# A change to a kernel

A Trainium2 kernel in Tile for eight cores. Each change is traced through the code before it is run; then its result is given, and at the end why.

## The inputs

From the reference program:

~~~python
kernel_name = 'mk_adaln_d1_jaxref_r4_f38356'
_drawn_inputs = setup_float32
def setup_float32(seed: int=0):
    np.random.seed(seed)
    _w = jnp.asarray
    def _L0_attn_setup():
        import jax, jax.numpy as jnp
        import numpy as np
        HEADS = 16
        DIM_HEAD = 64
        SCALE = DIM_HEAD ** (-0.5)
        key = jax.random.key(0)
        k1, k2, k3 = jax.random.split(key, 3)
        B, N, D = (4, 1024, 256)
        inner = HEADS * DIM_HEAD
        x = jax.random.normal(k1, (B, N, D), dtype=jnp.float32)
        w_qkv = jax.random.normal(k2, (D, 3 * inner), dtype=jnp.float32) * D ** (-0.5)
        w_out = jax.random.normal(k3, (inner, D), dtype=jnp.float32) * inner ** (-0.5)
        b_out = jnp.zeros((D,), dtype=jnp.float32)
        return {'x': x, 'w_qkv': w_qkv, 'w_out': w_out, 'b_out': b_out}
    _L0_attn_in = _L0_attn_setup()
    def _L0_ffn_setup():
        import jax, jax.numpy as jnp
        import numpy as np
        B, S, F, E, K = (4, 256, 256, 8, 2)
        H = 4 * F
        key = jax.random.key(0)
        ks = jax.random.split(key, 7)
        def xavier(k, shape):
            fan_in, fan_out = (shape[-2], shape[-1])
            scale = jnp.sqrt(6.0 / (fan_in + fan_out))
            return jax.random.uniform(k, shape, jnp.float32, -scale, scale)
        return {'x': jax.random.normal(ks[0], (B, S, F), jnp.float32), 'Wg': xavier(ks[1], (F, E)), 'bg': jnp.zeros((E,), jnp.float32), 'W1': xavier(ks[2], (E, F, H)), 'b1': jnp.zeros((E, H), jnp.float32), 'W2': xavier(ks[3], (E, H, F)), 'b2': jnp.zeros((E, F), jnp.float32)}
    _L0_ffn_in = _L0_ffn_setup()
    _L0_c = _w((lambda *s: np.random.randn(*s).astype(np.float32) * 0.05)(1, 256))
    _L0_wmod = _w((lambda *s: np.random.randn(*s).astype(np.float32) * 0.05)(256, 6 * 256) * 256 ** (-0.5))
    _d = {'L0_attn_x': _L0_attn_in['x'], 'L0_attn_w_qkv': _L0_attn_in['w_qkv'], 'L0_attn_w_out': _L0_attn_in['w_out'], 'L0_attn_b_out': _L0_attn_in['b_out'], 'L0_ffn_Wg': _L0_ffn_in['Wg'], 'L0_ffn_bg': _L0_ffn_in['bg'], 'L0_ffn_W1': _L0_ffn_in['W1'], 'L0_ffn_b1': _L0_ffn_in['b1'], 'L0_ffn_W2': _L0_ffn_in['W2'], 'L0_ffn_b2': _L0_ffn_in['b2'], 'L0_c': _L0_c, 'L0_wmod': _L0_wmod}
    _x0 = _d['L0_attn_x']
    _d['L0_attn_x'] = jax.random.normal(jax.random.fold_in(jax.random.key(0), 1), (1, 4096, 256), dtype=_x0.dtype)
    del _x0
    return _d
def setup_float32(seed=0):
    import zlib
    import numpy as np
    out = dict(_drawn_inputs(seed))
    spreads = {'L0_attn_b_out': (0.0, 0.32),
     'L0_ffn_bg': (0.0, 0.504),
     'L0_ffn_b1': (0.0, 0.512),
     'L0_ffn_b2': (0.0, 0.417)}
    factors = {}
    for name, (base, spread) in spreads.items():
        noise = np.random.default_rng([zlib.crc32(name.encode()), seed]).standard_normal(out[name].shape)
        drawn = base * np.exp(spread * noise) if base else spread * noise
        out[name] = jnp.asarray(drawn.astype(out[name].dtype))
    for name, factor in factors.items():
        out[name] = (out[name] * factor).astype(out[name].dtype)
    return out
def setup_inputs():
    return {k: jnp.asarray(v).astype(jnp.bfloat16) for k, v in setup_float32(0).items()}
~~~

## The kernel

This version passes the check below.

~~~python
import concourse.bass as bass
import concourse.mybir as mybir
from contextlib import ExitStack
from concourse.replica_groups import get_cc_xor_peer_info
BF = mybir.dt.bfloat16
F16 = mybir.dt.float16
F32 = mybir.dt.float32
I32 = mybir.dt.int32
ALU = mybir.AluOpType
ACT = mybir.ActivationFunctionType
AX = mybir.AxisListType
ET = mybir.EngineType
ALL = [list(range(8))]
NE = 8
def input_shard_spec():
    return {"L0_attn_x": (None, ("core_a", "core_b", "hbm"), None)}
def kernel(tc, ins, outs):
    nc = tc.nc
    V, S, T, G, SY = nc.vector, nc.scalar, nc.tensor, nc.gpsimd, nc.sync
    x, wqkv, wout, bout = (ins["L0_attn_x"], ins["L0_attn_w_qkv"], ins["L0_attn_w_out"], ins["L0_attn_b_out"])
    Wg, bg, W1, b1, W2, b2 = (ins["L0_ffn_" + k] for k in ("Wg", "bg", "W1", "b1", "W2", "b2"))
    cvec, wmod = ins["L0_c"], ins["L0_wmod"]
    out = outs[0]
    es = ExitStack()
    with es:
        P1 = es.enter_context(tc.sbuf_pool(name="const", bufs=1))
        es2 = ExitStack()
        E1 = es2.enter_context(tc.sbuf_pool(name="early", bufs=1))
        E2 = es2.enter_context(tc.sbuf_pool(name="earlyw", bufs=5))
        def sb(shape, dt, name):
            return P1.tile(shape, dt, name=name)
        def eb(shape, dt, name):
            return E1.tile(shape, dt, name=name)
        x_sb = eb([128, 4, 256], BF, "x_sb")
        x_r = x[0].rearrange("(c p) d -> p c d", p=128)
        SY.dma_start(out=x_sb[:, 0:2], in_=x_r[:, 0:2])
        S.dma_start(out=x_sb[:, 2:4], in_=x_r[:, 2:4])
        c_sb = eb([2, 128], BF, "c_sb")
        SY.dma_start(out=c_sb[:], in_=cvec[0].rearrange("(k p) -> k p", p=128))
        wm = eb([128, 2, 1536], BF, "wm")
        wm_r = wmod[:, :].rearrange("(k p) c -> p k c", p=128)
        SY.dma_start(out=wm[:, :, 0:768], in_=wm_r[:, :, 0:768])
        wq_r = wqkv[:, :].rearrange("(k p) c -> p k c", p=128)
        wqk = [[eb([128, 2, 512], BF, f"w{'qk'[i]}{h}") for h in range(2)] for i in range(2)]
        def load_qk(h):
            for i in range(2):
                SY.dma_start(out=wqk[i][h][:], in_=wq_r[:, :, i * 1024 + h * 512:i * 1024 + (h + 1) * 512])
        load_qk(0)
        SY.dma_start(out=wm[:, :, 768:1536], in_=wm_r[:, :, 768:1536])
        load_qk(1)
        bo = eb([128, 256], BF, "bo")
        SY.dma_start(out=bo[:], in_=bout[:].rearrange("(o d) -> o d", o=1).to_broadcast([128, 256]))
        wg = eb([128, 2, 8], BF, "wg")
        SY.dma_start(out=wg[:], in_=Wg[:, :].rearrange("(k p) e -> p k e", p=128))
        bgt = eb([1, 8], BF, "bgt")
        SY.dma_start(out=bgt[:], in_=bg[:].rearrange("(o d) -> o d", o=1))
        b1r = eb([64, 128], BF, "b1r")
        SY.dma_start(out=b1r[:], in_=b1[:, :].rearrange("e (c p) -> (e c) p", p=128))
        b2t = eb([8, 256], BF, "b2t")
        SY.dma_start(out=b2t[:], in_=b2[:, :])
        wv = eb([128, 2, 1024], BF, "wv")
        SY.dma_start(out=wv[:], in_=wq_r[:, :, 2048:3072])
        wo = eb([128, 8, 256], BF, "wo")
        SY.dma_start(out=wo[:], in_=wout[:, :].rearrange("(j p) c -> p j c", p=128))
        w1 = [sb([128, 2, 1024], BF, f"w1_{e}") for e in range(8)]
        w2 = [sb([128, 8, 256], BF, f"w2_{e}") for e in range(8)]
        def load_expert(e):
            return [SY.dma_start(out=w1[e][:], in_=W1[e].rearrange("(k p) h -> p k h", p=128)),
                    SY.dma_start(out=w2[e][:], in_=W2[e].rearrange("(k p) f -> p k f", p=128))]
        load_expert(0)
        Ye = [sb([128, 2, 512], BF, f"Ye{e}") for e in range(4)]
        ident = sb([128, 128], BF, "ident")
        G.memset(ident[:], 0.0)
        G.affine_select(out=ident[:], in_=ident[:], compare_op=ALU.not_equal, fill=1.0, base=0,
                        pattern=[[-1, 128]], channel_multiplier=1)
        onesq = sb([128, 128], BF, "onesq")
        V.memset(onesq[:], 1.0)
        wide = sb([128, 512], BF, "wide")
        V.memset(wide[:], 1.0)
        avg = sb([128, 128], BF, "avg")
        V.memset(avg[:], 1.0 / 256.0)
        eps = sb([128, 1], F32, "eps")
        V.memset(eps[:], 1e-5)
        tri = sb([128, 128], BF, "tri")
        G.affine_select(out=tri[:], in_=onesq[:], compare_op=ALU.is_gt, fill=0.0, base=0, pattern=[[1, 128]], channel_multiplier=-1)
        ones8 = sb([128, 8], F32, "ones8")
        V.memset(ones8[:], 1.0)
        tg = sb([128, 4, 2, 2], F32, "tg")
        G.iota(tg[:, :, :, 0], pattern=[[128, 4], [0, 2]], base=0, channel_multiplier=1, allow_small_or_imprecise_dtypes=True)
        iota8 = sb([128, 8], F32, "iota8")
        G.iota(iota8[:], pattern=[[1, 8]], base=0, channel_multiplier=0, allow_small_or_imprecise_dtypes=True)
        iotaf = sb([128, 1024], F16, "iotaf")
        G.iota(iotaf[:], pattern=[[1, 1024]], base=0, channel_multiplier=0, allow_small_or_imprecise_dtypes=True)
        cbd = eb([128, 8, 128], BF, "cbd")
        G.memset(cbd[:], 0.0)
        def rstd_of(mv, n, tile):
            lv = E2.tile([128, n], F32, name="lv")
            S.activation(out=lv[:], in_=mv, func=ACT.Ln, bias=eps[:, 0:1])
            S.activation(out=tile[:], in_=lv[:], func=ACT.Exp, scale=-0.5)
        PA = es2.enter_context(tc.psum_pool(name="psA", bufs=1))
        def bank(tag, dt=F32, bufs=1, name=None):
            return PA.tile([128, 512 if dt is F32 else 1024], dt, name=name or ("b_" + tag), tag=tag, bufs=bufs)
        def mod_cols(pm, js):
            for i, j in enumerate(js):
                for k in range(2):
                    T.matmul(pm[:, i:i + 1], lhsT=wm[:, k, j * 128:(j + 1) * 128], rhs=sc[:, k:k + 1], start=(k == 0), stop=(k == 1))
        def spin(n, tag, bufs=1):
            pd = bank(tag, bufs=bufs, name="spin")
            for _ in range(n):
                T.matmul(pd[:], lhsT=onesq[:], rhs=wide[:], start=True, stop=True)
        sg = eb([128, 2], F32, "sg")
        sc = eb([128, 2], BF, "sc")
        scb = eb([128, 2, 128], BF, "scb")
        modT = eb([128, 4], F32, "modT")
        st = eb([128, 4, 6], F32, "st1")
        mv = eb([128, 4, 2], F32, "mv1")
        r1 = eb([128, 4], F32, "r1")
        xh = eb([128, 4, 256], BF, "xh")
        hT = [eb([128, 512], BF, f"hT{k}") for k in range(2)]
        def front():
            spin(4, "u")
            S.preload_act_table_set("natural_log_exp_and_others")
            ps = bank("t", BF)
            T.transpose(ps[:, 0:2], c_sb[:], ident[0:2, 0:2])
            S.activation(out=sg[:], in_=ps[:, 0:2], func=ACT.Exp, scale=-1.0)
            spin(4, "u")
            for c in range(4):
                V.bn_stats(out=st[:, c, :], in_=x_sb[:, c, :])
                if c == 1:
                    V.tensor_scalar(out=sg[:], in0=sg[:], scalar1=1.0, scalar2=None, op0=ALU.add)
                if c == 2:
                    V.reciprocal(out=sg[:], in_=sg[:])
            V.tensor_tensor(out=sc[:], in0=ps[:, 0:2], in1=sg[:], op=ALU.mult)
            for c in range(4):
                V.bn_aggr(out=mv[:, c, :], in_=st[:, c, :])
            rstd_of(mv[:, :, 1], 4, r1)
            pm = bank("c", bufs=2, name="pm")
            mod_cols(pm, range(4))
            ga_rows(0)
            ga_rows(1)
            V.tensor_copy(out=modT[:, 0:2], in_=pm[:, 0:2])
            V.tensor_scalar(out=modT[:, 2:4], in0=pm[:, 2:4], scalar1=1.0, scalar2=None, op0=ALU.add)
            spin(2, "u")
            for c in range(4):
                V.tensor_scalar(out=xh[:, c, :], in0=x_sb[:, c, :], scalar1=mv[:, c, 0:1], scalar2=r1[:, c:c + 1],
                                op0=ALU.subtract, op1=ALU.mult)
            ga_rows(2)
            ga_rows(3)
            for i in range(2):
                pth = bank("tu"[i], BF, name="pth")
                for c in range(2):
                    for k in range(2):
                        T.transpose(pth[:, k * 256 + c * 128:k * 256 + (c + 1) * 128], xh[:, 2 * i + c, k * 128:(k + 1) * 128], ident[:])
                spin(2, "c", 2)
                for k in range(2):
                    dst, src = hT[k][:, i * 256:(i + 1) * 256], pth[:, k * 256:(k + 1) * 256]
                    if i:
                        V.tensor_scalar(out=dst, in0=src, scalar1=modT[:, 2 + k:3 + k], scalar2=modT[:, k:k + 1], op0=ALU.mult, op1=ALU.add)
                    else:
                        S.activation(out=dst, in_=src, func=ACT.Identity, scale=modT[:, 2 + k:3 + k], bias=modT[:, k:k + 1])
        JS = [range(0, 4), range(4, 6), range(6, 8)]
        qs = eb([128, 8, 8], F32, "qs")
        qr = eb([128, 8, 8], F32, "qr")
        eq, qn, ek = {}, {}, {}
        pctx = {}
        pay = [eb([128, 64 * len(js)], BF, f"pay{g}") for g, js in enumerate(JS)]
        allc = [eb([128, 8, 64 * len(js)], BF, f"allc{g}") for g, js in enumerate(JS)]
        bad = eb([128, 3], F32, "bad")
        SETS = (slice(0, 4), slice(4, 6), slice(6, 8))
        def project(i, w):
            pq = bank("mm", bufs=4, name="pqk")
            if i < 4:
                for k in range(2):
                    T.matmul(pq[:], lhsT=hT[k][:, i * 128:(i + 1) * 128], rhs=wqk[w][0][:, k, :], start=(k == 0), stop=(k == 1))
            else:
                g, p = divmod(i - 4, 2)
                for cc_ in range(2):
                    c = 2 * p + cc_
                    for k in range(2):
                        T.matmul(pq[:, cc_ * 256:(cc_ + 1) * 256], lhsT=hT[k][:, c * 128:(c + 1) * 128], rhs=wqk[w][1][:, k, g * 256:(g + 1) * 256],
                                 start=(k == 0), stop=(k == 1))
            e = E2.tile([128, 8, 64], BF, name=("eq", "ek")[w])
            S.activation(out=e[:].rearrange("p s d -> p (s d)"), in_=pq[:], func=ACT.Exp, scale=(0.125, 1.0)[w])
            (eq, ek)[w][i] = e
        def q_sum(i):
            V.tensor_reduce(out=qs[:, i], in_=eq[i][:], axis=AX.X, op=ALU.add)
            V.reciprocal(out=qr[:, i], in_=qs[:, i])
            qn[i] = E2.tile([128, 8, 64], BF, name="q_n")
        def q_scale(i, eng, a=0, b=8):
            eng.tensor_tensor(out=qn[i][:, a:b], in0=eq[i][:, a:b], in1=qr[:, i, a:b].unsqueeze(2).to_broadcast([128, b - a, 64]), op=ALU.mult)
        def context(g, c):
            i, o = (c, 0) if g == 0 else (2 + 2 * g + c // 2, (c % 2) * 4)
            if c == 0:
                pctx[g] = bank("c", bufs=2, name=f"pctx{g}")
            for j in range(len(JS[g])):
                for r in range(2):
                    T.matmul(pctx[g][64 * r:64 * r + 64, j * 64:(j + 1) * 64], lhsT=ek[i][:, o + 2 * j + r, :],
                             rhs=qn[i][:, o + 2 * j + r, :], start=(c == 0 and j == 0), stop=(c == 3), skip_group_check=True)
        def range_mark(g):
            smin = E2.tile([128, 1], F32, name="smin")
            V.tensor_reduce(out=smin[:], in_=qs[:, SETS[g]], axis=AX.XY, op=ALU.min)
            V.tensor_scalar(out=bad[:, g:g + 1], in0=smin[:], scalar1=1e-25, scalar2=1e30, op0=ALU.is_lt, op1=ALU.mult)
        def payload(g, cc):
            S.activation(out=pay[g][:], in_=pctx[g][:, 0:64 * len(JS[g])], func=ACT.Identity, bias=bad[:, g:g + 1])
            cc.remote_dma_broadcast_einops(allc[g][:], pay[g][:], remote_sem=cc.sems[g], repeat="R p f -> S p R f")
        wvT = eb([128, 8, 256], BF, "wvT")
        g_sb = eb([128, 8, 256], BF, "g_sb")
        m_sb = eb([128, 2, 256], BF, "m_sb")
        ga = eb([128, 256], F32, "ga")
        wog = eb([128, 8, 256], BF, "wog")
        bog = eb([128, 256], BF, "bog")
        live = {}
        def g_part(g, pg):
            js = JS[g]
            for i, j in enumerate(js):
                T.matmul(pg[i // 2][:, (i % 2) * 256:(i % 2 + 1) * 256], lhsT=cbd[:, j, :], rhs=wog[:, j, :], start=True, stop=True)
            for b in range(len(pg)):
                j0 = js[0] + 2 * b
                if g == 2:
                    S.activation(out=g_sb[:, j0, :], in_=pg[b][:, 0:256], func=ACT.Copy)
                    V.tensor_copy(out=g_sb[:, j0 + 1, :], in_=pg[b][:, 256:512])
                else:
                    S.activation(out=g_sb[:, j0:j0 + 2, :].rearrange("p j c -> p (j c)"), in_=pg[b][:], func=ACT.Copy)
        def m_js(js):
            pM = live["pM"]
            for j in js:
                for k in range(2):
                    T.matmul(pM[:, k * 256:(k + 1) * 256], lhsT=wvT[:, j, k * 128:(k + 1) * 128], rhs=g_sb[:, j, :],
                             start=(j == 0 and k == 0), stop=(j == 7), skip_group_check=True)
        def x1_first():
            pa = live["pa"]
            for c in range(4):
                T.matmul(pa[c // 2][:, (c % 2) * 256:(c % 2 + 1) * 256], lhsT=ident[:], rhs=x_sb[:, c, :], start=(c % 2 == 0), stop=False, skip_group_check=True)
        def x1_first_t():
            px = live["px"]
            for f in range(2):
                for c in range(4):
                    T.matmul(px[f][:, c * 128:(c + 1) * 128], lhsT=x_sb[:, c, f * 128:(f + 1) * 128], rhs=ident[:], start=(c == 0), stop=False, skip_group_check=True)
        def x1_last():
            pa, px, pM = live["pa"], live["px"], live["pM"]
            for k in range(2):
                S.activation(out=m_sb[:, k, :], in_=pM[:, k * 256:(k + 1) * 256], func=ACT.Copy)
            x1_first()
            x1_first_t()
            for c in range(4):
                for k in range(2):
                    T.matmul(pa[c // 2][:, (c % 2) * 256:(c % 2 + 1) * 256], lhsT=hT[k][:, c * 128:(c + 1) * 128], rhs=m_sb[:, k, :],
                             start=False, stop=(k == 1), skip_group_check=True)
            for f in range(2):
                for k in range(2):
                    T.matmul(px[f][:], lhsT=m_sb[:, k, f * 128:(f + 1) * 128], rhs=hT[k][:], start=False, stop=(k == 1), skip_group_check=True)
        DI = mybir.DependencyInfo
        DC, DR = mybir.DependencyClass, mybir.DependencyReason
        SYNC, NS = DI(DC.Sync, DR.DATA), DI(DC.NoSync, DR.DATA)
        ok = eb([128, 8], F32, "ok")
        ok2 = eb([128, 8], F32, "ok2")
        ks = eb([128, 8], F32, "ks")
        okc = eb([128, 1], BF, "okc")
        kr = eb([128, 8], F32, "kr")
        def normalize(g, src3):
            s0, n = slice(JS[g][0], JS[g][-1] + 1), len(JS[g])
            i = V.tensor_reduce(out=ks[:, s0], in_=src3, axis=AX.X, op=ALU.add)
            if g == 2:
                V.tensor_scalar(out=ok[:], in0=ks[:], scalar1=1e-25, scalar2=None, op0=ALU.is_ge)
            V.reciprocal(out=kr[:, s0], in_=ks[:, s0])
            if g == 2:
                V.scalar_tensor_tensor(out=ok2[:], in0=ks[:], scalar=1e25, in1=ok[:], op0=ALU.is_le, op1=ALU.mult)
            for lo in (0, 64):
                V.tensor_tensor(out=cbd[lo:lo + 64, s0, lo:lo + 64], in0=src3[lo:lo + 64],
                                in1=kr[lo:lo + 64, s0].unsqueeze(2).to_broadcast([64, n, 64]), op=ALU.mult)
                if g == 2 and lo == 0:
                    with nc.allow_low_precision("sums of at most eight ones"):
                        V.tensor_reduce(out=okc[:], in_=ok2[:], axis=AX.X, op=ALU.add)
            return i
        def total(g):
            pcs = bank("c", bufs=2, name="pcs")
            n = 64 * len(JS[g])
            for r in range(8):
                T.matmul(pcs[:, 0:n], lhsT=ident[:], rhs=allc[g][:, r, :], start=(r == 0), stop=(r == 7))
            return pcs[:, 0:n].rearrange("p (j d) -> p j d", d=64)
        flg = eb([1, 1], I32, "flg")
        modB = sb([128, 4], F32, "modB")
        gbc = sb([128, 2], F32, "gbc")
        wgm = eb([128, 2, 8], BF, "wgm")
        wgc = eb([128, 2, 8], BF, "wgc")
        sbb = eb([128, 2, 128], BF, "sbb")
        bgb = eb([128, 8], F32, "bgb")
        b1T = sb([128, 64], F32, "b1T")
        b2g = sb([128, 2, 8], F32, "b2g")
        ptv = {}
        def wv_transpose(h):
            ptv[h] = bank("tu"[h], BF, name="ptv")
            for jj in range(4):
                for k in range(2):
                    j = 4 * h + jj
                    T.transpose(ptv[h][:, jj * 256 + k * 128:jj * 256 + (k + 1) * 128], wv[:, k, j * 128:(j + 1) * 128], ident[:])
        def wv_copy(h):
            S.activation(out=wvT[:, 4 * h:4 * h + 4, :].rearrange("p j d -> p (j d)"), in_=ptv[h][:], func=ACT.Copy)
        gr = eb([128, 256], F32, "gr")
        gs = eb([128, 256], F32, "gs")
        def ga_rows(step):
            if step == 0:
                for k in range(2):
                    G.tensor_copy(out=scb[:, k, :], in_=sc[:, k:k + 1].to_broadcast([128, 128]))
            if step == 1:
                pg = bank("t", name="pga")
                for k in range(2):
                    T.matmul(pg[:, 0:256], lhsT=scb[:, k, :], rhs=wm[:, k, 512:768], start=(k == 0), stop=(k == 1))
                S.activation(out=gr[:], in_=pg[:, 0:256], func=ACT.Copy)
            if step == 2:
                V.tensor_scalar(out=gs[:], in0=gr[:], scalar1=0.0, scalar2=-0.5, op0=ALU.is_ge, op1=ALU.add)
            if step == 3:
                V.scalar_tensor_tensor(out=gr[:], in0=gr[:], scalar=4.0, in1=gs[:], op0=ALU.mult, op1=ALU.mult)
            if step == 4:
                V.scalar_tensor_tensor(out=ga[:], in0=gr[:], scalar=0.5, in1=gs[:], op0=ALU.max, op1=ALU.mult)
                G.tensor_tensor(out=bog[:], in0=bo[:], in1=ga[:], op=ALU.mult)
        def add_bog():
            V.tensor_tensor(out=x_sb[:], in0=x_sb[:], in1=bog[:].unsqueeze(1).to_broadcast([128, 4, 256]), op=ALU.add)
        def scale_wo(eng, a, b):
            eng.tensor_tensor(out=wog[:, a:b, :], in0=wo[:, a:b, :], in1=ga[:].unsqueeze(1).to_broadcast([128, b - a, 256]), op=ALU.mult)
        pmod = {}
        def second_mod_a():
            pm2 = pmod["pm2"] = bank("u", name="pm2")
            mod_cols(pm2, (6, 7, 8, 9, 10, 11))
        gsg = eb([128, 2], F32, "gsg")
        gmg = eb([128, 2], F32, "gmg")
        def second_mod_v(step):
            pm2 = pmod["pm2"]
            if step == 0:
                V.tensor_copy(out=modB[:, 0:2], in_=pm2[:, 0:2])
                V.tensor_scalar(out=modB[:, 2:4], in0=pm2[:, 2:4], scalar1=1.0, scalar2=None, op0=ALU.add)
                V.tensor_scalar(out=gsg[:], in0=pm2[:, 4:6], scalar1=0.0, scalar2=-0.5, op0=ALU.is_ge, op1=ALU.add)
            else:
                V.scalar_tensor_tensor(out=gmg[:], in0=pm2[:, 4:6], scalar=4.0, in1=gsg[:], op0=ALU.mult, op1=ALU.mult)
                V.scalar_tensor_tensor(out=gbc[:], in0=gmg[:], scalar=0.5, in1=gsg[:], op0=ALU.max, op1=ALU.mult)
        def second_mod_b():
            for k in range(2):
                G.tensor_scalar(out=wgm[:, k, :], in0=wg[:, k, :], scalar1=modB[:, 2 + k:3 + k], scalar2=None, op0=ALU.mult)
                G.tensor_copy(out=sbb[:, k, :], in_=modB[:, k:k + 1].to_broadcast([128, 128]))
        def second_mod_c():
            pb = bank("c", bufs=2, name="pbg")
            for k in range(2):
                T.matmul(pb[:, 8:16], lhsT=avg[:], rhs=wgm[:, k, :], start=(k == 0), stop=(k == 1))
            for k in range(2):
                T.matmul(pb[:, 0:8], lhsT=sbb[:, k, :], rhs=wg[:, k, :], start=(k == 0), stop=False)
            T.matmul(pb[:, 0:8], lhsT=wide[0:1, 0:128], rhs=bgt[:], start=False, stop=True)
            V.tensor_copy(out=bgb[:], in_=pb[:, 0:8])
            V.tensor_tensor(out=wgc[:], in0=wgm[:], in1=pb[:, 8:16].unsqueeze(1).to_broadcast([128, 2, 8]), op=ALU.subtract)
        def biases():
            pb1 = bank("t", BF, name="pb1")
            T.transpose(pb1[:, 0:64], b1r[:], ident[0:64, 0:64])
            for f in range(2):
                T.transpose(pb1[:, 64 + 8 * f:72 + 8 * f], b2t[:, f * 128:(f + 1) * 128], ident[0:8, 0:8])
            S.activation(out=b1T[:], in_=pb1[:, 0:64], func=ACT.Copy)
            for f in range(2):
                S.activation(out=b2g[:, f, :], in_=pb1[:, 64 + 8 * f:72 + 8 * f], func=ACT.Copy, scale=gbc[:, f:f + 1])
        MAN = {ET.PE, ET.Activation, ET.DVE}
        FRONT = {ET.PE, ET.Activation, ET.DVE, ET.Pool}
        with tc.collective(replica_groups=ALL, shared_outs=[a[:] for a in allc], sems=3) as cc:
            with tc.manual_schedule(engines=FRONT):
                front()
                ga_rows(4)
                for i in range(3):
                    project(i, 0)
                    q_sum(i)
                    q_scale(i, G)
                    project(i, 1)
                    if i == 0:
                        second_mod_a()
                    else:
                        second_mod_v(i - 1)
                project(3, 0)
                q_sum(3)
                q_scale(3, G)
                project(3, 1)
                range_mark(0)
                project(4, 0)
                q_sum(4)
                q_scale(4, G)
                project(5, 0)
                project(4, 1)
                project(5, 1)
                for c in range(4):
                    context(0, c)
                payload(0, cc)
                q_sum(5)
                q_scale(5, G)
                range_mark(1)
                scale_wo(V, 6, 8)
                project(6, 0)
                q_sum(6)
                q_scale(6, G)
                project(7, 0)
                q_sum(7)
                q_scale(7, V)
                range_mark(2)
                project(6, 1)
                project(7, 1)
                for c in range(4):
                    context(1, c)
                scale_wo(G, 0, 2)
                payload(1, cc)
                cc.wait_inc(cc.sems[0], 16, acquire=[allc[0][:]])
                pcs0 = total(0)
                for c in range(4):
                    context(2, c)
                payload(2, cc)
                scale_wo(G, 2, 4)
                second_mod_b()
                for e in range(4):
                    G.memset(Ye[e][:], 0.0)
                for h in range(2):
                    wv_transpose(h)
                    wv_copy(h)
                normalize(0, pcs0)
                scale_wo(V, 4, 6)
                cc.wait_inc(cc.sems[1], 16, acquire=[allc[1][:]])
                pcs1 = total(1)
                normalize(1, pcs1)
                pg1, pg2 = [bank("mm", bufs=4, name=f"pg{i}") for i in (1, 2)]
                live["pa"] = [bank("mm", bufs=4, name=f"pa{i}") for i in range(2)]
                live["pM"] = bank("u", name="pM")
                pg0 = [bank("t", name="pg"), bank("c", bufs=2, name="pg")]
                g_part(0, pg0)
                cc.wait_inc(cc.sems[2], 16, acquire=[allc[2][:]])
                pcs2 = total(2)
                arrived = normalize(2, pcs2)
                g_part(1, [pg1])
                biases()
                m_js((0, 1))
                pf = bank("t", name="pf")
                T.matmul(pf[0:1, 0:1], lhsT=okc[:], rhs=onesq[:, 0:1], start=True, stop=True)
                V.tensor_scalar(out=flg[:], in0=pf[0:1, 0:1], scalar1=1023.5, scalar2=None, op0=ALU.is_lt)
                g_part(2, [pg2])
                add_bog()
                m_js((2, 3))
                second_mod_c()
                m_js((4, 5, 6, 7))
                live["px"] = [bank("mm", bufs=4, name=f"px{i}") for i in range(2)]
        for e in range(1, 8):
            for d in load_expert(e):
                tc.add_manual_dep(d.ins, arrived.ins.name, SYNC, reason="after the exchange")
        unsafe = nc.values_load(flg[0:1, 0:1], min_val=0, max_val=1, skip_runtime_bounds_check_because="a comparison gives 0 or 1")
        with tc.If(unsafe > 0):
            with tc.sbuf_pool(name="fb", bufs=1) as FB:
                qf = FB.tile([128, 4, 1024], BF, name="qf")
                kf = FB.tile([128, 4, 1024], BF, name="kf")
                km = FB.tile([128, 8], F32, name="km")
                kn = FB.tile([128, 8], F32, name="kn")
                payf = FB.tile([128, 520], F32, name="payf")
                allf = FB.tile([128, 8, 520], F32, name="allf")
                for j in range(8):
                    pk = bank("c", bufs=2, name="pkf")
                    for k in range(2):
                        T.matmul(pk[:], lhsT=wqk[1][j // 4][:, k, (j % 4) * 128:(j % 4 + 1) * 128], rhs=hT[k][:], start=(k == 0), stop=(k == 1))
                    V.tensor_reduce(out=km[:, j:j + 1], in_=pk[:], axis=AX.X, op=ALU.max)
                    V.tensor_scalar(out=kn[:, j:j + 1], in0=km[:, j:j + 1], scalar1=-1.0, scalar2=None, op0=ALU.mult)
                    ekT = FB.tile([128, 512], BF, name="ekT", bufs=2)
                    S.activation(out=ekT[:], in_=pk[:], func=ACT.Exp, bias=kn[:, j:j + 1])
                    pt = bank("t", BF, name="ptf")
                    for c in range(4):
                        T.transpose(pt[:, c * 128:(c + 1) * 128], ekT[:, c * 128:(c + 1) * 128], ident[:])
                    V.tensor_copy(out=kf[:, :, j * 128:(j + 1) * 128], in_=pt[:, 0:512].rearrange("p (c e) -> p c e", e=128))
                for h, c in [(h, c) for h in range(2) for c in range(4)]:
                    pq = bank("c", bufs=2, name="pqf")
                    for k in range(2):
                        T.matmul(pq[:], lhsT=hT[k][:, c * 128:(c + 1) * 128], rhs=wqk[0][h][:, k, :], start=(k == 0), stop=(k == 1))
                    q3 = pq[:].rearrange("p (g d) -> p g d", d=64)
                    qm = FB.tile([128, 8], F32, name="qm", bufs=2)
                    V.tensor_reduce(out=qm[:], in_=q3, axis=AX.X, op=ALU.max)
                    qd = FB.tile([128, 8, 64], F32, name="qd", bufs=1)
                    V.tensor_tensor(out=qd[:], in0=q3, in1=qm[:].unsqueeze(2).to_broadcast([128, 8, 64]), op=ALU.subtract)
                    S.activation(out=qd[:], in_=qd[:], func=ACT.Exp, scale=0.125)
                    V.tensor_reduce(out=qm[:], in_=qd[:], axis=AX.X, op=ALU.add)
                    V.reciprocal(out=qm[:], in_=qm[:])
                    V.tensor_tensor(out=qf[:, c, h * 512:(h + 1) * 512].rearrange("p (g d) -> p g d", d=64), in0=qd[:],
                                    in1=qm[:].unsqueeze(2).to_broadcast([128, 8, 64]), op=ALU.mult)
                for j in range(8):
                    pc = bank("t", name="pcf")
                    for c in range(4):
                        T.matmul(pc[:, 0:128], lhsT=kf[:, c, j * 128:(j + 1) * 128], rhs=qf[:, c, j * 128:(j + 1) * 128], start=(c == 0), stop=(c == 3))
                    for lo in (0, 64):
                        V.tensor_copy(out=payf[lo:lo + 64, j * 64:(j + 1) * 64], in_=pc[lo:lo + 64, lo:lo + 64])
                V.tensor_copy(out=payf[:, 512:520], in_=km[:])
                with tc.collective(replica_groups=ALL, shared_outs=[allf[:]], sems=1) as cf:
                    cf.remote_dma_broadcast_einops(allf[:], payf[:], remote_sem=cf.sems[0], repeat="R p f -> S p R f")
                    cf.wait_inc(cf.sems[0], 16, acquire=[allf[:]])
                mm_ = FB.tile([128, 8], F32, name="mm_")
                V.tensor_copy(out=x_sb[0:1, 0, 0:1], in_=x_sb[0:1, 0, 0:1])
                wr = FB.tile([128, 8, 8], F32, name="wr")
                acc = FB.tile([128, 8, 64], F32, name="acc")
                tm = FB.tile([128, 8, 64], F32, name="tm")
                V.tensor_reduce(out=mm_[:], in_=allf[:, :, 512:520].rearrange("p r j -> p j r"), axis=AX.X, op=ALU.max)
                V.tensor_tensor(out=wr[:], in0=allf[:, :, 512:520], in1=mm_[:].unsqueeze(1).to_broadcast([128, 8, 8]), op=ALU.subtract)
                S.activation(out=wr[:], in_=wr[:], func=ACT.Exp)
                for r in range(8):
                    dst = tm if r else acc
                    V.tensor_tensor(out=dst[:], in0=allf[:, r, 0:512].rearrange("p (j d) -> p j d", d=64),
                                    in1=wr[:, r, :].unsqueeze(2).to_broadcast([128, 8, 64]), op=ALU.mult)
                    if r:
                        V.tensor_tensor(out=acc[:], in0=acc[:], in1=tm[:], op=ALU.add)
                for g, js in enumerate(JS):
                    normalize(g, acc[:, js[0]:js[-1] + 1, :])
                    g_part(g, [bank("t", name="pg"), bank("c", bufs=2, name="pg")][:len(js) // 2])
                    m_js(js)
        with tc.manual_schedule(engines=MAN):
            pa, px = live["pa"], live["px"]
            pac = [pa[c // 2][:, (c % 2) * 256:(c % 2 + 1) * 256] for c in range(4)]
            st2 = eb([128, 4, 6], F32, "st2")
            mv2 = eb([128, 4, 2], F32, "mv2")
            x1T = eb([128, 2, 512], BF, "x1T")
            x1_last()
            spin(2, "c", 2)
            for f in range(2):
                S.activation(out=x1T[:, f, :], in_=px[f][:], func=ACT.Copy)
            for c in range(4):
                V.bn_stats(out=st2[:, c, :], in_=pac[c])
            for c in range(4):
                V.bn_aggr(out=mv2[:, c, :], in_=st2[:, c, :])
            r2 = eb([128, 4], F32, "r2")
            rstd_of(mv2[:, :, 1], 4, r2)
            pl = bank("t", name="pl")
            for c in range(4):
                for k in range(2):
                    T.matmul(pl[:, c * 8:(c + 1) * 8], lhsT=x1T[:, k, c * 128:(c + 1) * 128], rhs=wgc[:, k, :], start=(k == 0), stop=(k == 1))
            spin(7, "c", 2)
            L = eb([128, 4, 8], F32, "L")
            V.tensor_tensor(out=L[:], in0=pl[:, 0:32].rearrange("p (c e) -> p c e", e=8), in1=r2[:].unsqueeze(2).to_broadcast([128, 4, 8]), op=ALU.mult)
            V.tensor_tensor(out=L[:], in0=L[:], in1=bgb[:].unsqueeze(1).to_broadcast([128, 4, 8]), op=ALU.add)
            nmr = eb([128, 4], F32, "nmr")
            V.scalar_tensor_tensor(out=nmr[:], in0=mv2[:, :, 0], scalar=-1.0, in1=r2[:], op0=ALU.mult, op1=ALU.mult)
            m8 = sb([128, 4, 8], F32, "m8")
            i8 = eb([128, 4, 8], mybir.dt.uint32, "i8")
            for c in range(4):
                V.max(out=m8[:, c, :], in_=L[:, c, :])
            for c in range(4):
                V.max_index(out=i8[:, c, :], in_max=m8[:, c, :], in_values=L[:, c, :])
            oh = sb([128, 4, 2, 8], F32, "oh")
            V.tensor_tensor(out=oh[:], in0=iota8[:].unsqueeze(1).unsqueeze(1).to_broadcast([128, 4, 2, 8]),
                            in1=i8[:, :, 0:2].unsqueeze(3).to_broadcast([128, 4, 2, 8]), op=ALU.is_equal)
            dl = sb([128, 4, 8], F32, "dl")
            V.tensor_tensor(out=dl[:], in0=m8[:], in1=m8[:, :, 0:1].to_broadcast([128, 4, 8]), op=ALU.subtract)
            mask = sb([128, 4, 8], BF, "mask")
            V.tensor_tensor(out=mask[:], in0=oh[:, :, 0], in1=oh[:, :, 1], op=ALU.add)
            pcn = bank("u", name="pcn")
            for c in range(4):
                T.matmul(pcn[:, 0:8], lhsT=onesq[:], rhs=mask[:, c, :], start=(c == 0), stop=(c == 3))
            pr = bank("t", name="pr")
            prk = pr[:, 0:32].rearrange("p (c e) -> p c e", e=8)
            T.matmul(pr[:, 0:32], lhsT=tri[:], rhs=mask[:].rearrange("p c e -> p (c e)"), start=True, stop=False, skip_group_check=True)
            for c in range(3):
                T.matmul(prk[:, c + 1:4, :], lhsT=onesq[:], rhs=mask[:, c:c + 1, :].to_broadcast([128, 3 - c, 8]), start=False, stop=(c == 2), skip_group_check=True)
            spin(2, "c", 2)
            posm = sb([128, 4, 8], F32, "posm")
            V.tensor_scalar(out=posm[:], in0=mask[:], scalar1=-4096.0, scalar2=4096.0, op0=ALU.mult, op1=ALU.add)
            cnt_n = sb([128, 8], I32, "cnt_n")
            cnt_o = sb([128, 8], I32, "cnt_o")
            V.tensor_scalar(out=cnt_n[:], in0=pcn[:, 0:8], scalar1=1.0, scalar2=None, op0=ALU.max)
            cinc = eb([128, 8], F32, "cinc")
            Pm0 = sb([128, 4, 512], BF, "Pm0")
            V.tensor_tensor(out=posm[:], in0=posm[:], in1=prk, op=ALU.add)
            for c in range(4):
                V.tensor_scalar(out=Pm0[:, c, :], in0=iotaf[:, 0:512], scalar1=posm[:, c, 0:1], scalar2=None, op0=ALU.is_equal)
                if c == 0:
                    V.tensor_tensor_scan(out=cinc[:], data0=ones8[:], data1=pcn[:, 0:8], initial=0.0, op0=ALU.mult, op1=ALU.add)
                if c == 1:
                    V.tensor_tensor(out=cnt_o[:], in0=cinc[:], in1=pcn[:, 0:8], op=ALU.subtract)
            rk = sb([128, 4, 8], F32, "rk")
            V.tensor_tensor(out=rk[:], in0=prk, in1=cnt_o[:].unsqueeze(1).to_broadcast([128, 4, 8]), op=ALU.add)
            xh2 = sb([128, 4, 256], BF, "xh2")
            ex = sb([128, 4, 8], F32, "ex")
            x1 = sb([128, 4, 256], F32, "x1")
            for i in range(2):
                S.activation(out=x1[:, 2 * i:2 * i + 2, :].rearrange("p c d -> p (c d)"), in_=pa[i][:], func=ACT.Copy)
            for c in range(4):
                S.activation(out=xh2[:, c, :], in_=pac[c], func=ACT.Identity, scale=r2[:, c:c + 1], bias=nmr[:, c:c + 1])
            S.activation(out=ex[:], in_=dl[:], func=ACT.Exp)
            S.preload_act_table(ACT.Gelu_apprx_tanh)
        es2.close()
        _, nreg = nc.values_load_multi_w_load_instructions(cnt_n[0:1, 0:8], engines=[ET.PE, ET.Activation, ET.DVE], min_val=1, max_val=512,
                                                          skip_runtime_bounds_check_because="a count of 512 tokens clamped to at least 1")
        _, oreg = nc.values_load_multi_w_load_instructions(cnt_o[0:1, 0:8], engines=[ET.DVE, ET.Pool], min_val=0, max_val=1024,
                                                          skip_runtime_bounds_check_because="a prefix of counts that add up to 1024")
        moves = {}
        for eng in (V, T, S):
            for e0 in (0, 4):
                mvs = eng.move_shape([eng.shape_register(e0 + i) for i in range(4)], [[(1, nreg[e0 + i])] for i in range(4)])
                for i in range(4):
                    moves[eng.engine, e0 + i] = mvs
        def dyn(eng, e, ap):
            return ap.shape_from_register(eng.shape_register(e))
        def after_move(eng, e, inst):
            tc.add_manual_dep(inst.ins, moves[eng.engine, e].ins.name, NS, reason="shape register")
        W = es.enter_context(tc.sbuf_pool(name="work", bufs=2, reuse_waits="tile"))
        F1 = es.enter_context(tc.sbuf_pool(name="ffn", bufs=1, reuse_waits="tile"))
        PF = es.enter_context(tc.psum_pool(name="psF", bufs=1, reuse_waits="tile"))
        def fb(shape, dt, name):
            return F1.tile(shape, dt, name=name)
        DP = es.enter_context(tc.tile_pool(name="dram", bufs=1, space=bass.MemoryType.DRAM))
        tab = DP.tile([1024, 2], F32, name="tab")
        YT = fb([128, 2, 1536], BF, "YT")
        GT = fb([128, 8, 512], BF, "GT")
        Yp = fb([128, 8, 256], BF, "Yp")
        y = fb([128, 4, 256], BF, "y")
        ally = fb([128, 4, 8, 256], BF, "ally")
        Pm, X, gl, gx, py = {0: Pm0}, {}, {}, {}, {}
        def build_p(e, c):
            if c == 0:
                Pm[e] = W.tile([128, 4, 512], BF, name="Pm", bufs=3)
            i = V.tensor_scalar(out=dyn(V, e, Pm[e][:, c, :]), in0=dyn(V, e, iotaf[:, 0:512]), scalar1=posm[:, c, e:e + 1], scalar2=None, op0=ALU.is_equal)
            after_move(V, e, i)
        def gather(e, s, act=False):
            k, c = divmod(s, 4)
            if s == 0:
                X[e] = W.tile([128, 2, 512], BF, name="X", bufs=2)
            if c == 0:
                gx[e, k] = PF.tile([128, 512], F32, name="gx", tag="gx", bufs=2)
            i = T.matmul(dyn(T, e, gx[e, k][:]), lhsT=xh2[:, c, k * 128:(k + 1) * 128], rhs=dyn(T, e, Pm[e][:, c, :]), start=(c == 0), stop=(c == 3))
            after_move(T, e, i)
            if c == 3 and act:
                i = S.activation(out=dyn(S, e, X[e][:, k, :]), in_=dyn(S, e, gx[e, k][:]), func=ACT.Identity, scale=modB[:, 2 + k:3 + k], bias=modB[:, k:k + 1])
                after_move(S, e, i)
            elif c == 3:
                i = V.tensor_scalar(out=dyn(V, e, X[e][:, k, :]), in0=dyn(V, e, gx[e, k][:]), scalar1=modB[:, 2 + k:3 + k], scalar2=modB[:, k:k + 1], op0=ALU.mult, op1=ALU.add)
                after_move(V, e, i)
        def layer1(e, m):
            if m == 0:
                gl[e] = W.tile([128, 8, 512], BF, name="gl", bufs=2)
            ph = PF.tile([128, 512], F32, name="ph", tag="ph", bufs=4)
            for k in range(2):
                i = T.matmul(dyn(T, e, ph[:]), lhsT=w1[e][:, k, m * 128:(m + 1) * 128], rhs=dyn(T, e, X[e][:, k, :]), start=(k == 0), stop=(k == 1))
                after_move(T, e, i)
            i = S.activation(out=dyn(S, e, gl[e][:, m, :]), in_=dyn(S, e, ph[:]), func=ACT.Gelu_apprx_tanh, bias=b1T[:, e * 8 + m:e * 8 + m + 1])
            after_move(S, e, i)
        def evac2(e, f, eng):
            dst, src = dyn(eng, e, Ye[e % 4][:, f, :]), dyn(eng, e, py[e, f][:])
            if eng is S:
                i = S.activation(out=dst, in_=src, func=ACT.Identity, scale=gbc[:, f:f + 1], bias=b2g[:, f, e:e + 1])
            else:
                i = V.tensor_scalar(out=dst, in0=src, scalar1=gbc[:, f:f + 1], scalar2=b2g[:, f, e:e + 1], op0=ALU.mult, op1=ALU.add)
            after_move(eng, e, i)
            if f == 1:
                (V if e > 5 else G).tensor_copy(out=YT[:, :, bass.ds(oreg[e], 512)], in_=Ye[e % 4][:])
        def layer2(e, f, m):
            if m == 0:
                py[e, f] = PF.tile([128, 512], F32, name="py", tag=f"py{f}" if e < 7 else "gx", bufs=1 if e < 7 else 2)
            i = T.matmul(dyn(T, e, py[e, f][:]), lhsT=w2[e][:, m, f * 128:(f + 1) * 128], rhs=dyn(T, e, gl[e][:, m, :]), start=(m == 0), stop=(m == 7))
            after_move(T, e, i)
        ppos = fb([128, 4, 2], F32, "ppos")
        pi = fb([128, 4, 2], I32, "pi")
        row = fb([128, 4, 2], I32, "row")
        tk = fb([128, 8, 2], F32, "tk")
        def gates():
            ssum = W.tile([128, 4], F32, name="ssum")
            V.tensor_reduce(out=ssum[:], in_=ex[:], axis=AX.X, op=ALU.add)
            den = W.tile([128, 4], F32, name="den")
            V.tensor_tensor(out=den[:], in0=ex[:, :, 0], in1=ex[:, :, 1], op=ALU.add)
            pp8 = W.tile([128, 4, 2, 8], F32, name="pp8")
            V.tensor_tensor(out=pp8[:], in0=oh[:], in1=rk[:].unsqueeze(2).to_broadcast([128, 4, 2, 8]), op=ALU.mult)
            V.scalar_tensor_tensor(out=den[:], in0=ssum[:], scalar=1e-8, in1=den[:], op0=ALU.mult, op1=ALU.add)
            V.tensor_reduce(out=ppos[:], in_=pp8[:], axis=AX.X, op=ALU.add)
            V.reciprocal(out=den[:], in_=den[:])
            V.tensor_copy(out=pi[:], in_=ppos[:])
            V.tensor_tensor(out=tg[:, :, :, 1], in0=ex[:, :, 0:2], in1=den[:].unsqueeze(2).to_broadcast([128, 4, 2]), op=ALU.mult)
            V.tensor_scalar(out=row[:], in0=pi[:], scalar1=127, scalar2=3, op0=ALU.bitwise_and, op1=ALU.logical_shift_left)
            V.tensor_scalar(out=pi[:], in0=pi[:], scalar1=7, scalar2=None, op0=ALU.logical_shift_right)
            V.tensor_tensor(out=row[:], in0=row[:], in1=pi[:], op=ALU.add)
            puts = []
            for c in range(4):
                for i in range(2):
                    d = G.indirect_dma_start(out=tab[:, :], out_offset=bass.IndirectOffsetOnAxis(ap=row[:, c, i:i + 1].bitcast(mybir.dt.uint32), axis=0), in_=tg[:, c, i, :], in_offset=None)
                    for q in puts:
                        tc.declare_no_dep(d.ins, q.ins, reason="every pair has a row of its own")
                    puts.append(d)
            d = SY.dma_start(out=tk[:], in_=tab[:, :].rearrange("(p b) t -> p b t", b=8))
            for q in puts:
                tc.add_manual_dep(d.ins, q.ins.name, SYNC, reason="all rows of the table")
        def scatter_matrix(b):
            V.tensor_scalar(out=GT[:, b, :], in0=iotaf[:, 0:512], scalar1=tk[:, b, 0:1], scalar2=tk[:, b, 1:2], op0=ALU.is_equal, op1=ALU.mult)
        out_r = out[0].rearrange("(r c p) d -> p c r d", c=4, p=128)
        with tc.manual_schedule(engines=MAN):
            for s in range(8):
                gather(0, s, act=(s == 7))
            for c in range(4):
                build_p(1, c)
            for s in range(8):
                layer1(0, s)
                if s < 4:
                    gather(1, 2 * s)
                    gather(1, 2 * s + 1)
                    build_p(2, s)
            gates()
            for e in range(7):
                for s in range(8):
                    layer1(e + 1, s)
                    f, q = divmod(s, 4)
                    for m in (2 * q, 2 * q + 1):
                        layer2(e, f, m)
                    if e + 2 < 8 and s < 4:
                        gather(e + 2, 2 * s)
                        gather(e + 2, 2 * s + 1)
                    if q == 3:
                        evac2(e, f, V)
                    if e + 3 < 8 and s in (4, 5):
                        build_p(e + 3, 2 * (s - 4))
                        build_p(e + 3, 2 * (s - 4) + 1)
                    if e == 5 and s >= 2:
                        scatter_matrix(s - 2)
                    if e == 6 and s < 2:
                        scatter_matrix(s + 6)
            for m in range(8):
                for f in range(2):
                    layer2(7, f, m)
            for f in range(2):
                evac2(7, f, (S, V)[f])
            warm = PF.tile([128, 512], F32, name="warm", tag="ph", bufs=4)
            for _ in range(4):
                T.matmul(warm[:], lhsT=onesq[:], rhs=wide[:], start=True, stop=True)
            po = {}
            def y_blocks(h):
                tag, n = (("py0", 1), ("py1", 1), ("gx", 2), ("gx", 2))[h]
                tr = PF.tile([128, 512], BF, name="ty", tag=tag, bufs=n)
                for bb in range(2):
                    for f in range(2):
                        b = 2 * h + bb
                        T.transpose(tr[:, bb * 256 + f * 128:bb * 256 + (f + 1) * 128], YT[:, f, b * 128:(b + 1) * 128], ident[:])
                dst = Yp[:, 2 * h:2 * h + 2, :].rearrange("p b f -> p (b f)")
                if h == 1:
                    S.activation(out=dst, in_=tr[:], func=ACT.Copy)
                else:
                    V.tensor_copy(out=dst, in_=tr[:])
            def combine(c, h):
                if h == 0:
                    po[c] = PF.tile([128, 512], F32, name="po", tag="ph", bufs=4)
                for b in (2 * h, 2 * h + 1):
                    T.matmul(po[c][:, 0:256], lhsT=GT[:, b, c * 128:(c + 1) * 128], rhs=Yp[:, b, :], start=(b == 0), stop=(b == 7))
            for h in range(4):
                y_blocks(h)
            for c in range(4):
                for h in range(4):
                    combine(c, h)
        with tc.collective(replica_groups=ALL, shared_outs=[ally[:]], sems=4) as cc:
            for c in range(4):
                V.tensor_tensor(out=y[:, c, :], in0=po[c][:, 0:256], in1=x1[:, c, :], op=ALU.add)
                for arm in tc.SwitchCoreId([ET.Pool, ET.SP], n=128):
                    rank = arm.logical % 8
                    if rank:
                        peer = get_cc_xor_peer_info(arm.logical % 128, rank)
                        mask_ = peer.peer_dma_mask
                        while mask_.bit_count() > NE:
                            mask_ &= mask_ - 1
                        cc.remote_dma(ally[:, c, rank], y[:, c, :], remote_sem=cc.sems[c], pid=peer.peer_pid,
                                      routing_id=peer.peer_routing_id, dma_engine_mask=mask_)
                    else:
                        if c == 0:
                            cc.wait_entry_barrier(synchronizes=[ally[:]])
                        G.dma_start(out=out_r[:, c, 0], in_=y[:, c])
                        cc.wait_inc(cc.sems[c], 7 * NE, acquire=[ally[:, c]])
                        SY.dma_start(out=out_r[:, c, 1:8], in_=ally[:, c, 1:8])
~~~

## The check

Each version is built for the chip and then run in the instruction-level simulator with its race detector on. The run must end, and the outputs must be finite and agree with the reference within bounds. A version can fail by a data race, a semaphore race, a deadlock, NaN or inf, wrong values, a read of memory that it has not written, or a refusal by the build. The simulator fills memory that was never written with NaN and refuses most reads of bytes that still belong to an earlier tile. Tile gives a tile its slot at its first write; tiles of one tag take their slots in the order in which the code first writes them, while other ready work may be reordered; a deadlock over slots is found when the kernel is built. The race detector takes semaphore waits and drains, with what follows from them, as order. Queue order serves between TensorE's matmuls and transposes, except in the row-tile case below; on another engine it does not order a compute instruction's write after an earlier compute instruction's read, whatever the distance. It also counts as data races, when nothing orders them, two engines on one PSUM bank and 32-partition quadrant, reads included; two matmuls from different row tiles of one tiling mode into one bank and quadrant; and two Pool instructions in which different Q7 cores both read or both write the same 16 partitions, the cores being counted from each operand's start partition. A wait on an engine's compute instruction covers its earlier compute instructions. Most reads of SBUF or PSUM bytes last written under another tensor's name are refused, padding included.

## Change 1, to the kernel above

~~~diff
--- before.py
+++ after.py
@@ -579,7 +579,7 @@
         es2.close()
         _, nreg = nc.values_load_multi_w_load_instructions(cnt_n[0:1, 0:8], engines=[ET.PE, ET.Activation, ET.DVE], min_val=1, max_val=512,
                                                           skip_runtime_bounds_check_because="a count of 512 tokens clamped to at least 1")
-        _, oreg = nc.values_load_multi_w_load_instructions(cnt_o[0:1, 0:8], engines=[ET.DVE, ET.Pool], min_val=0, max_val=1024,
+        _, oreg = nc.values_load_multi_w_load_instructions(cnt_o[0:1, 0:8], engines=[ET.DVE, ET.Pool, ET.Activation], min_val=0, max_val=1024,
                                                           skip_runtime_bounds_check_because="a prefix of counts that add up to 1024")
         moves = {}
         for eng in (V, T, S):
@@ -604,6 +604,10 @@
         y = fb([128, 4, 256], BF, "y")
         ally = fb([128, 4, 8, 256], BF, "ally")
         Pm, X, gl, gx, py = {0: Pm0}, {}, {}, {}, {}
+        gxb = [PF.tile([128, 512], F32, name=f"gx{k}", tag=f"gx{k}") for k in range(2)]
+        pyb = [PF.tile([128, 512], F32, name=f"py{f}", tag=f"py{f}") for f in range(2)]
+        def fill(t):
+            T.matmul(t[:], lhsT=onesq[:], rhs=wide[:], start=True, stop=True)
         def build_p(e, c):
             if c == 0:
                 Pm[e] = W.tile([128, 4, 512], BF, name="Pm", bufs=3)
@@ -614,7 +618,7 @@
             if s == 0:
                 X[e] = W.tile([128, 2, 512], BF, name="X", bufs=2)
             if c == 0:
-                gx[e, k] = PF.tile([128, 512], F32, name="gx", tag="gx", bufs=2)
+                gx[e, k] = gxb[k]
             i = T.matmul(dyn(T, e, gx[e, k][:]), lhsT=xh2[:, c, k * 128:(k + 1) * 128], rhs=dyn(T, e, Pm[e][:, c, :]), start=(c == 0), stop=(c == 3))
             after_move(T, e, i)
             if c == 3 and act:
@@ -633,17 +637,21 @@
             i = S.activation(out=dyn(S, e, gl[e][:, m, :]), in_=dyn(S, e, ph[:]), func=ACT.Gelu_apprx_tanh, bias=b1T[:, e * 8 + m:e * 8 + m + 1])
             after_move(S, e, i)
         def evac2(e, f, eng):
-            dst, src = dyn(eng, e, Ye[e % 4][:, f, :]), dyn(eng, e, py[e, f][:])
+            if e > 5:
+                dst, src = YT[:, f, bass.ds(oreg[e], 512)], py[e, f][:]
+            else:
+                dst, src = dyn(eng, e, Ye[e % 4][:, f, :]), dyn(eng, e, py[e, f][:])
             if eng is S:
                 i = S.activation(out=dst, in_=src, func=ACT.Identity, scale=gbc[:, f:f + 1], bias=b2g[:, f, e:e + 1])
             else:
                 i = V.tensor_scalar(out=dst, in0=src, scalar1=gbc[:, f:f + 1], scalar2=b2g[:, f, e:e + 1], op0=ALU.mult, op1=ALU.add)
-            after_move(eng, e, i)
-            if f == 1:
-                (V if e > 5 else G).tensor_copy(out=YT[:, :, bass.ds(oreg[e], 512)], in_=Ye[e % 4][:])
+            if e < 6:
+                after_move(eng, e, i)
+                if f == 1:
+                    G.tensor_copy(out=YT[:, :, bass.ds(oreg[e], 512)], in_=Ye[e % 4][:])
         def layer2(e, f, m):
             if m == 0:
-                py[e, f] = PF.tile([128, 512], F32, name="py", tag=f"py{f}" if e < 7 else "gx", bufs=1 if e < 7 else 2)
+                py[e, f] = pyb[f] if e < 7 else gxb[f]
             i = T.matmul(dyn(T, e, py[e, f][:]), lhsT=w2[e][:, m, f * 128:(f + 1) * 128], rhs=dyn(T, e, gl[e][:, m, :]), start=(m == 0), stop=(m == 7))
             after_move(T, e, i)
         ppos = fb([128, 4, 2], F32, "ppos")
@@ -679,8 +687,12 @@
             V.tensor_scalar(out=GT[:, b, :], in0=iotaf[:, 0:512], scalar1=tk[:, b, 0:1], scalar2=tk[:, b, 1:2], op0=ALU.is_equal, op1=ALU.mult)
         out_r = out[0].rearrange("(r c p) d -> p c r d", c=4, p=128)
         with tc.manual_schedule(engines=MAN):
+            for t in gxb:
+                fill(t)
             for s in range(8):
                 gather(0, s, act=(s == 7))
+            for t in pyb:
+                fill(t)
             for c in range(4):
                 build_p(1, c)
             for s in range(8):
@@ -700,7 +712,7 @@
                         gather(e + 2, 2 * s)
                         gather(e + 2, 2 * s + 1)
                     if q == 3:
-                        evac2(e, f, V)
+                        evac2(e, f, S if (e, f) == (6, 1) else V)
                     if e + 3 < 8 and s in (4, 5):
                         build_p(e + 3, 2 * (s - 4))
                         build_p(e + 3, 2 * (s - 4) + 1)
@@ -714,12 +726,11 @@
             for f in range(2):
                 evac2(7, f, (S, V)[f])
             warm = PF.tile([128, 512], F32, name="warm", tag="ph", bufs=4)
-            for _ in range(4):
+            for _ in range(3):
                 T.matmul(warm[:], lhsT=onesq[:], rhs=wide[:], start=True, stop=True)
             po = {}
             def y_blocks(h):
-                tag, n = (("py0", 1), ("py1", 1), ("gx", 2), ("gx", 2))[h]
-                tr = PF.tile([128, 512], BF, name="ty", tag=tag, bufs=n)
+                tr = PF.tile([128, 512], BF, name="ty", tag=("py0", "py1", "gx0", "gx1")[h])
                 for bb in range(2):
                     for f in range(2):
                         b = 2 * h + bb
~~~

### Trace

1. The hunks, in order.
- `cnt_o` loads: `ET.Activation` joins the engines that receive `oreg`.
- New `gxb` and `pyb`: four `[128, 512]` F32 PSUM tiles under tags `gx0`, `gx1`, `py0`, `py1`, plus `fill`, a full-width matmul.
- `gather`: `gx[e, k]` becomes `gxb[k]`, no longer a fresh tile of a two-slot tag.
- `evac2`: for e > 5 all 512 PSUM columns go straight to `YT[:, f, bass.ds(oreg[e], 512)]`, with static shape and no `after_move`. For e < 6 the old path stays, with the copy on Pool.
- `layer2`: `pyb[f]` for e < 7, `gxb[f]` for e = 7.
- Schedule: `fill` on `gxb` before expert 0's gathers and on `pyb` after them. `evac2(6, 1)` moves to ScalarE.
- Tail: three warm matmuls instead of four; `y_blocks` uses the four tags in turn.

2. PSUM space. Before: `gx` with 2, `py0`, `py1`, and `ph` with 4 make 8 banks. Now `gx0`, `gx1`, `py0`, `py1` at the pool's `bufs=1` and `ph` with 4 make 8 × 2 KiB = 16 KiB, exactly the partition. The `ty` tiles are `[128, 512]` BF, 1 KiB padded to a bank. `warm` and `po` still use `ph`. It fits.

3. The Activation registers. `oreg[6]` and `oreg[7]` are used on ScalarE by `evac2(6, 1, S)` and `evac2(7, 0, S)`, and on DVE by `evac2(6, 0, V)` and `evac2(7, 1, V)`. Both engines are in the new list. Activation now holds 8 counts and 8 offsets, the same set that DVE held. `cnt_o` is made by `sb`, so it survives `es2.close()`; its write on V precedes the load.

4. Bounds and legality of the new destination. `oreg` has `max_val=1024`, and 1024 + 512 = 1536 is the last extent of `YT`. The output is BF in SBUF at a whole-element offset. The Trainium skill (SBUF) allows an operand at any multiple of its element size. The source is one PSUM tensor of 512 F32 columns, with `[128, 1]` scale and bias. Neither operand of the four evacuations has a register shape, so no `move_shape` must come before them.

5. Are all 512 columns of `py[6, f]` written before the full read? `layer2` writes only `nreg[e]` columns. `fill(t)` on `pyb` first writes all 512 columns of each tile with `start=True, stop=True`: each value is a sum of 128 ones, 128.0. Experts 0 to 6 then overwrite a prefix of the same tensor. The bytes past count 6 hold 128.0 or an older expert's partial-width result, always finite and under the same tensor's name. For e = 7, `gxb[f]` was filled at the start, written by gathers 0 to 7, then by `layer2(7, f, m)`. Both are covered.

6. Can the cleared written-bits hurt that full read? `layer2` at m = 0 has `start=True`, which clears the bits of the whole 2 KiB bank. Columns past the count then have bit clear and data kept. The Trainium skill (PSUM) says that such bytes keep their old data and stay readable by VectorE and ScalarE. `mod_cols` does the same thing in the kernel: each `pm[:, i:i + 1]` start clears the bits of earlier columns, which are then read. For accumulation itself, m = 1..7 add only on the columns that m = 0 wrote, and no other group is open in the bank: `gxb[0]` runs c = 0..3 to completion before the next group starts. Closed.

7. Does the surplus corrupt `YT`? Take counts n6, n7 and o7 = o6 + n6, o7 + n7 = 1024. Expert 6 writes [o6, o6 + 512); its true part is [o6, o7). Expert 7 writes [o7, o7 + 512) after it, and o6 + 512 ≤ o7 + 512, so all surplus of 6 is overwritten. The true part of 7 ends at 1024; its surplus lies in 1024..1535. `y_blocks` reads `b * 128` up to 7 × 128 + 128 = 1024, never the surplus. Pool's copies for e = 0..5 have the same shape from `Ye`, initially zeroed. With n6 = 0 the clamped single column is at o6 = o7, overwritten. With n7 = 0 the write starts at 1024. Values hold if the write order does.

8. Is the order of `YT` writes kept over engines? Row f = 0: Pool (e = 5), V (6), S (7). Row f = 1: Pool (5), S (6), V (7). Every neighbouring pair is on two engines, and the slices overlap in `YT[:, f, ...]` with run-time offsets. Tile records write-after-write on the tensor and generates the semaphore; a dynamic offset leaves the whole range 0..1535 of that row as the possible extent, so the pairs meet. The previous form depended on the same treatment between `G` and `V` copies. Queue order is not relied upon for any of these pairs.

9. Reuse of one tile instead of new slots. Gather 0 writes `gxb[0]`, V reads it at s = 3, and gather 1 writes it again while layer 1 of expert 0 runs. The write-after-read is from V (or S, for `act=True` on `gxb[1]`) to TensorE, inside one tensor, so Tile places a wait there. Middle trip: at e = 3, s = 0, gather 5 writes `gxb[0]`, last read for `X[4]` at e = 2, s = 1. Last trip: gather 7 runs at e = 5, s = 0..3, and its reads are on V in e = 5; `layer2(7, f, 0)` comes after the e = 6 loop. For `pyb[0]`, `evac2(e, 0, V)` at s = 3 precedes `layer2(e + 1, 0, 0)` in the next trip. Cross-engine bank contact is ordered by the same waits.

10. Deadlock by the fills or by the tail? PF overlays the psA banks, perhaps in another arrangement. The fills wait for readers such as `rk` on V, all written before the FFN block and none needing an FFN matmul. TensorE reaches `fill(pyb)` after gather 0, with nothing behind it that those readers need. In the tail, `ty` h = 0 waits for `evac2(6, 0, V)`, h = 1 for `evac2(6, 1, S)`, h = 2 for `evac2(7, 0, S)`, h = 3 for `evac2(7, 1, V)`. All stand earlier in their queues, and the matmuls feeding them stand before `y_blocks` on TensorE. S order is `layer1(7, 7)`, `evac2(6, 1)`, `evac2(7, 0)`; V order is `evac2(6, 0)`, `evac2(7, 1)`. `evac2(7, 0, S)` needs V's earlier one, and `evac2(7, 1, V)` needs S's earlier one: no cycle.

11. Remaining places. `Ye[2]` and `Ye[3]` lose experts 6 and 7 as users, and no reader of them remains for those two experts. Identity on ScalarE after the Gelu table was already used by `evac2(7, 0, S)`; the Trainium skill (ScalarE) lists copy and identity as filler in every set. `fill` reads `onesq` and `wide`, both `sb` tiles, alive throughout. Three warm matmuls still write all of `warm`, which nobody reads.

12. The riskiest new access is the 512-column read of a PSUM tile whose last group wrote only a prefix. It closes by `for t in gxb: fill(t)` and `for t in pyb: fill(t)`, on tiles that keep one name. The next risk is the order of overlapping `YT` writes on V and S, closed by Tile's tracking within one tensor. No fault was found, so the forecast is that the version passes.

Verdict before the run: it passes the check (chance of passing: 86 in 100).

### Result

The version passed the check.

## Why change 1 passed

A near version read memory that it had not written, or went out of bounds:

~~~text
concourse.bass_interp.WorkerFailure: Worker process crashed during simulation: 1 (exit code 1), 2 (exit code 1), 3 (exit code 1), 4 (exit code 1), 5 (exit code 1), 6 (exit code 1), 7 (exit code 1), 8 (exit code 1)
Worker 1 raised RuntimeError: Attempt to read data for psum tensor py_1783 (id: 175) accessed memory that's potentially conflicting with
- pa0_597 (line 102, id: 37)
(The other workers' errors are in this exception's `raised`, and on stderr.)
~~~

From that version to this one:

~~~diff
--- before.py
+++ after.py
@@ -605,4 +605,8 @@
         ally = fb([128, 4, 8, 256], BF, "ally")
         Pm, X, gl, gx, py = {0: Pm0}, {}, {}, {}, {}
+        gxb = [PF.tile([128, 512], F32, name=f"gx{k}", tag=f"gx{k}") for k in range(2)]
+        pyb = [PF.tile([128, 512], F32, name=f"py{f}", tag=f"py{f}") for f in range(2)]
+        def fill(t):
+            T.matmul(t[:], lhsT=onesq[:], rhs=wide[:], start=True, stop=True)
         def build_p(e, c):
             if c == 0:
@@ -615,5 +619,5 @@
                 X[e] = W.tile([128, 2, 512], BF, name="X", bufs=2)
             if c == 0:
-                gx[e, k] = PF.tile([128, 512], F32, name="gx", tag="gx", bufs=2)
+                gx[e, k] = gxb[k]
             i = T.matmul(dyn(T, e, gx[e, k][:]), lhsT=xh2[:, c, k * 128:(k + 1) * 128], rhs=dyn(T, e, Pm[e][:, c, :]), start=(c == 0), stop=(c == 3))
             after_move(T, e, i)
@@ -648,5 +652,5 @@
         def layer2(e, f, m):
             if m == 0:
-                py[e, f] = PF.tile([128, 512], F32, name="py", tag=f"py{f}" if e < 7 else "gx", bufs=1 if e < 7 else 2)
+                py[e, f] = pyb[f] if e < 7 else gxb[f]
             i = T.matmul(dyn(T, e, py[e, f][:]), lhsT=w2[e][:, m, f * 128:(f + 1) * 128], rhs=dyn(T, e, gl[e][:, m, :]), start=(m == 0), stop=(m == 7))
             after_move(T, e, i)
@@ -684,6 +688,10 @@
         out_r = out[0].rearrange("(r c p) d -> p c r d", c=4, p=128)
         with tc.manual_schedule(engines=MAN):
+            for t in gxb:
+                fill(t)
             for s in range(8):
                 gather(0, s, act=(s == 7))
+            for t in pyb:
+                fill(t)
             for c in range(4):
                 build_p(1, c)
@@ -723,6 +731,5 @@
             po = {}
             def y_blocks(h):
-                tag, n = (("py0", 1), ("py1", 1), ("gx", 2), ("gx", 2))[h]
-                tr = PF.tile([128, 512], BF, name="ty", tag=tag, bufs=n)
+                tr = PF.tile([128, 512], BF, name="ty", tag=("py0", "py1", "gx0", "gx1")[h])
                 for bb in range(2):
                     for f in range(2):
~~~

The riskiest place is `py[e, f][:]` in `evac2` for e > 5: it reads all 512 PSUM columns, while `layer2` writes only the register-set prefix through `dyn(T, e, py[e, f][:])`. What keeps it right is `T.matmul(t[:], lhsT=onesq[:], rhs=wide[:], start=True, stop=True)` in `fill`, run over `gxb` and `pyb`, together with `pyb[f] if e < 7 else gxb[f]`, which puts every expert's result in one of these four filled tiles, so the columns past the count hold finite values written under that name.

The near version made a fresh tile in `layer2` for each expert, with no fill. Its message names a read of psum tensor `py_1783` over bytes still held by `pa0_597`, a tile of the earlier pool: the columns past the count had never been written under the new name. The message does not give the expert; experts 6 and 7 are the ones read at full width.

The surplus is finite but wrong for its rows; it does no harm because expert 7's `YT[:, f, bass.ds(oreg[e], 512)]` write covers expert 6's surplus, and expert 7's begins at 1024, past the last column `y_blocks` reads.

On a chip. No chip run of this version is shown, and a pass in the simulator leaves that open.

The trace in hindsight. The forecast was right. Steps 5 and 12 decided it, with step 7 for the surplus. Step 9 says "gather 7 runs at e = 5, s = 0..3, and its reads are on V in e = 5; `layer2(7, f, 0)` comes after the e = 6 loop", which agrees with the loop. Step 10's waits of the `ty` tiles and its queue orders on S and V agree with the code, and no cycle follows. Step 8 rested on a guess that Tile treats the dynamic offset as covering the whole row; the clean run settles that the overlapping writes were ordered. It also settles the tail's slots.

To carry over. When a register-shaped read of PSUM is widened to the full tile, check that every column was written earlier under that same tile's name, and that the surplus columns it copies are overwritten or never read.
